# A change to a kernel

A Trainium2 kernel in raw Bass. Each change is traced through the code before it is run; then its result is given, and at the end why.

## The inputs

The reference program's inputs, by name, type and shape:

~~~text
x: float32 [8, 2048, 128]
adj: float32 [8, 2048, 2048]
nodemask: int32 [8, 2048]
L0_gnn_kernel: float32 [128, 128]
L1_gnn_Wr1: float32 [128, 128]
L1_gnn_Wx1: float32 [128, 128]
L1_gnn_b1: float32 [128]
L1_gnn_g1: float32 [128]
L1_gnn_be1: float32 [128]
L1_gnn_Wr2: float32 [128, 128]
L1_gnn_Wx2: float32 [128, 128]
L1_gnn_b2: float32 [128]
L1_gnn_g2: float32 [128]
L1_gnn_be2: float32 [128]
L1_gnn_Wr3: float32 [128, 128]
L1_gnn_Wx3: float32 [128, 128]
L1_gnn_b3: float32 [128]
L1_gnn_g3: float32 [128]
L1_gnn_be3: float32 [128]
L1_gnn_Wl: float32 [384, 128]
L1_gnn_bl: float32 [128]
~~~

## The kernel

This version passes the check below. Parts that the changes do not touch are left out, as marked.

~~~python
import concourse.bass as bass
from concourse import mybir
from contextlib import ExitStack
ALU = mybir.AluOpType
ACT = mybir.ActivationFunctionType
AX = mybir.AxisListType
F32 = mybir.dt.float32
F16 = mybir.dt.float16
U8 = mybir.dt.uint8
I8 = mybir.dt.int8
I32 = mybir.dt.int32
P = 128
ROUND2 = 1.5 * 2.0 ** 24
CODE = 8192.0
def row(buf, gp, q, lo, hi):
    return buf[:, bass.ds(gp * 2 + q, 1), lo:hi].rearrange("p a c -> p (a c)")
def rows4(t):
    return t[:].rearrange("p (a c) -> p a c", a=4)
def over_columns(t, n, width=P):
    return t.rearrange("p (g o) -> p g o", o=1).broadcast_to([P, n, width])
def over_blocks(t, n):
    return t.rearrange("p (o c) -> p o c", o=1).broadcast_to([P, n, t.shape[1]])
def dilate(nc, adj, adj_t, mask, x, x_diag, params, keep, removed_cols, u_dram, maskv):
    G, N, _ = adj.shape
    NB = N // P
    NQ = N // 512
    HB = NB // 2
    RING = 3
    TRING = 3
    assert G == N // P // 2
    AWAY = 3
    LAG = 2
    with ExitStack() as ctx:
        def sb(name, shape, dt):
            return ctx.enter_context(nc.sbuf_tensor(name, shape, dt))
        def ps(name, shape, dt):
            return ctx.enter_context(nc.psum_tensor(name, shape, dt))
        def sem(name):
            return ctx.enter_context(nc.semaphore(name))
# ... lines 40 to 122 left out
        def dist_count(t):
            return 2 * min(t, (NB - 1) * G) + max(0, t - (NB - 1) * G)
        def half_sums(u):
            return [("sum", u // 2, (u % 2) * HB + j) for j in range(HB)]
        reads = {(-1, 0): [("sign", 0, g) for g in range(G)]}
        for b in range(NB):
# ... lines 129 to 136 left out
        def sign_count(b, g):
            return first_read[b - 1, 0] + g + 1
        def agg_t(h):
            return tile_ring[:, (h + 1) * NB % TRING, :]
        def copies(b):
            cut = b + 1
            return [(i, lo, hi, kept) for i in range(2)
                    for lo, hi, kept in ((i * HB, min(cut, (i + 1) * HB), True), (max(cut, i * HB), (i + 1) * HB, False))
                    if lo < hi]
        def copied(t, half=0):
            b, g = divmod(t, G)
            return (G * sum(len(copies(i)) for i in range(b)) + (g * len(copies(b)) if g else 0)
                    + (sum(c[0] < half for c in copies(b)) if half else 0))
        def join_count(t):
            return max(0, min(t, 2 * G) - G) + 2 * max(0, t - 2 * G)
        def stores(b):
            return sum((i >= 1) + (i + 2 < NB) for i in range(b)) * G
        block = ctx.enter_context(nc.Block())
        def wait(eng, s, value):
            if value > 0:
                eng.wait_ge(s, value)
        @block.sync
        def _(sp):
            sp.dma_start(maski[:], mask).then_inc(mask_in, 16)
            def load_reads(key, some=slice(None)):
                for i, (kind, m, n) in list(enumerate(reads[key]))[some]:
                    t = first_read[key] + i
                    rows, g = (m, n) if kind == "sign" else (n, m)
                    wait(sp, adj_read, t - RING + 1)
                    sp.dma_start(adj_ring[:, t % RING, :], adj[g, rows * P:(rows + 1) * P, :]).then_inc(adj_in[t % RING], 16)
            load_reads((-1, 0))
            sp.dma_start(w0[:], params[:, 0, :]).then_inc(params_in, 16)
            sp.dma_start(diag[:], x_diag).then_inc(params_in, 16)
            for b in range(NB):
                if 1 <= b < NB - 1:
                    sp.wait_ge(cols_stored, 16 * stores(b))
                    wait(sp, joined, join_count(b * G))
                    sp.dma_start(removed_in[(b + 1) % 2][:, :, 0:b * P],
                                 removed_cols[:, (b + 1) * P:(b + 2) * P, 0:b * P].rearrange("g p c -> p g c")
                                 ).then_inc(removed_loaded, 16)
                load_reads((b, 0))
                if b % 2 == 0:
                    wait(sp, u_ready, b // 2)
                    sp.dma_start(xin[:], x[b // 2]).then_inc(x_in, 16)
                for j in range(HB):
                    t = b * HB + j
                    rows = (b % 2) * HB + j
                    wait(sp, tile_used, t - TRING + 1)
                    if rows == 0:
                        wait(sp, w0_done, b // 2 * NQ)
                    sp.dma_start(tile_ring[:, t % TRING, :], adj_t[b // 2, rows * P:(rows + 1) * P, :]).then_inc(tile_in[t % TRING], 16)
                    load_reads((b, 1), slice(j, j + 1))
        @block.gpsimd
        def _(pool):
            nc.gpsimd.memset(ident[:], 0.0).then_inc(consts, 1)
            nc.gpsimd.memset(above[:], 1.0).then_inc(consts, 1)
            nc.gpsimd.memset(ones[:], 1.0).then_inc(consts, 1)
            nc.gpsimd.memset(onesf[:], 1.0).then_inc(consts, 1)
            pool.wait_ge(consts, 4)
            nc.gpsimd.affine_select(out=ident[:], in_=ident[:], compare_op=ALU.not_equal, fill=1.0, base=0,
                                    pattern=[[-1, P]], channel_multiplier=1).then_inc(consts, 1)
            nc.gpsimd.affine_select(out=above[:], in_=above[:], compare_op=ALU.is_gt, fill=0.0, base=0,
                                    pattern=[[1, P]], channel_multiplier=-1).then_inc(consts, 1)
            def store_own(b):
                lo = b * P
                pool.wait_ge(own_kept, b + 1)
                pool.dma_start(keep[:, lo:lo + P, lo:lo + P].rearrange("g p c -> p g c"), keep_own[:]).then_inc(own_stored, 16)
            for b in range(NB):
# ... lines 205 to 207 left out
                for g in range(G):
                    t = b * G + g
                    pool.wait_ge(aways, t + 1)
                    nc.gpsimd.tensor_copy(own_gone[:, g, :], away[:, t % AWAY, lo:lo + P]).then_inc(own_saved, 1)
                    if b >= 1:
                        r = t - G
                        pool.wait_ge(joined, join_count(t + 1))
                        wait(pool, rows_stored[r % 2], 16 * (r // 2))
                        nc.gpsimd.tensor_scalar(keep_row[:, r % 2, 0:lo], away[:, t % AWAY, 0:lo], -1.0, 1.0,
                                                ALU.mult, ALU.add).then_inc(rows_ready, 1)
                        pool.wait_ge(rows_ready, r + 1)
                        pool.dma_start(keep[g, lo:lo + P, 0:lo], keep_row[:, r % 2, 0:lo]).then_inc(rows_stored[r % 2], 16)
                    if g == 0 and b % 2 == 0:
# ... lines 221 to 223 left out
                        wait(pool, u_stored, 16 * h)
                        nc.gpsimd.tensor_tensor(ybuf[:], xin[:], over_columns(dinv[:, h, :], NB), ALU.mult).then_inc(y_ready, 1)
                    t = b * HB + g
                    rows = (b % 2) * HB + g
                    pool.wait_ge(tile_in[t % TRING], 16 * (t // TRING + 1))
                    own_cols = tile_ring[:, t % TRING, rows * P:(rows + 1) * P]
                    nc.gpsimd.affine_select(out=own_cols, in_=own_cols, compare_op=ALU.not_equal, fill=1.0, base=0,
                                            pattern=[[-1, P]], channel_multiplier=1).then_inc(tile_ready, 1)
                h = b // 2
                if b % 2 == 1:
                    pool.wait_ge(relu_ready, (h + 1) * NB)
                    nc.gpsimd.tensor_tensor(ybuf[:], ybuf[:], xin[:], ALU.add).then_inc(u_ready, 1)
                    pool.wait_ge(u_ready, h + 1)
                    pool.dma_start(u_dram[h], ybuf[:]).then_inc(u_stored, 16)
# ... lines 238 to 243 left out
        def _(act):
# ... lines 245 to 260 left out
            for b in range(NB):
# ... lines 262 to 267 left out
                W = (b + 1) * P
# ... lines 269 to 312 left out
            def turn_own(b):
                pe.wait_ge(own_ready, b + 1)
                for g in range(G):
                    mm = pe.transpose(turned_own[:, g, :], own[b % 2][:, g, :], ident[:])
                mm.then_inc(own_turned, 1)
# ... lines 318 to 368 left out
        def _(dve):
            steps = [0]
            def then(ins):
                steps[0] += 1
                ins.then_inc(step, 1)
                dve.wait_ge(step, steps[0])
            def begin(ins):
                steps[0] += 1
                ins.then_inc(step, 1)
# ... lines 378 to 387 left out
            def bc(t):
                return over_columns(t[:], G)
            def scan(g, cols, m, start):
                width = cols.stop - cols.start
                v.tensor_tensor_scan(rank[:, g, cols], ones[:].broadcast_to([P, width]), m[:, g, cols], start,
                                     ALU.mult, ALU.add).then_inc(step, 1)
                steps[0] += 1
            def own_cols(b):
                dve.wait_ge(adj_read, sign_count(b, G - 1))
                v.tensor_copy(own[b % 2][:], member[b % 2][:, :, b * P:(b + 1) * P]).then_inc(own_ready, 1)
            def take_out(b, g):
                if b >= 2:
                    before = slice(0, (b - 1) * P)
                    m = member[b % 2]
                    dve.wait_ge(removed_loaded, 16 * (b - 1))
                    v.tensor_tensor(m[:, g, before], m[:, g, before], removed_in[b % 2][:, g, before], ALU.is_gt).then_inc(lower, 1)
            def first_ranks(b, g):
                wait(dve, aways, (b - 1) * G + g + 1)
                scan(g, slice(b * P, N), member[b % 2], 0.0)
                if b >= 2:
                    dve.wait_ge(lower, (b - 2) * G + g + 1)
                    scan(g, slice(0, (b - 1) * P), member[b % 2], 0.0)
            def keep_own_cols(b):
                dve.wait_ge(cols_ready, copied((b + 1) * G))
                dve.wait_ge(own_saved, (b + 1) * G)
                wait(dve, own_stored, 16 * b)
                v.scalar_tensor_tensor(keep_own[:], own_gone[:], 0.0, cols_out[:, b, :, :], ALU.is_equal,
                                       ALU.mult).then_inc(own_kept, 1)
# ... lines 416 to 418 left out
            for b in range(NB):
# ... lines 420 to 447 left out
                with dve.While(lambda: dve.snap(still) != 0):
                    done = dve.snap(rounds)
                    K = 13
                    k = [0]
                    def start(ins):
                        k[0] += 1
                        ins.then_inc(in_round, 1)
                    def link(ins):
                        start(ins)
                        dve.wait_ge(in_round, done * K + k[0])
# ... lines 458 to 529 left out
def passes(nc, adj_t, params, keep_dram, u_dram, maskv, x1_dram, r_dram, out):
    G, N, _ = adj_t.shape
    NB = N // P
    NQ = N // 512
    RING = 7
    KRING = 6
    PASSES = 3
    DELAY = 4
    DVE_DEG = (1, 4, 7, 10, 13)
    LAST = PASSES * G
    with ExitStack() as ctx:
        def sb(name, shape, dt=F32):
            return ctx.enter_context(nc.sbuf_tensor(name, shape, dt))
        def sem(name):
            return ctx.enter_context(nc.semaphore(name))
        ring = sb("ring", [P, RING, N])
        keep = sb("keep", [P, KRING, N], U8)
        y = sb("y", [P, G, NB, P])
        hbuf = [sb(f"hbuf{i}", [P, NB, P]) for i in range(2)]
        h_t = [sb(f"h_t{i}", [P, NB, P]) for i in range(2)]
        agg_t = sb("agg_t2", [P, N])
        obuf = sb("obuf", [P, NB, P])
        x1_buf = sb("x1_buf", [P, NB, P])
        deg_pool = [y[:, i].rearrange("p a c -> p (a c)") for i in (0, 1)]
        deg_dve = [y[:, i].rearrange("p a c -> p (a c)") for i in (2, 3)]
        w = sb("w", [P, 19, P])
        ident = sb("identf", [P, P])
        ones = sb("ones_f", [P, P])
        sums = sb("sums", [P, 2, 512])
        gain = sb("gain", [P, P])
        shift = sb("shift", [P, P])
        mean = sb("mean", [P, P])
        var = sb("var", [P, P])
        gain_col = sb("gain_col", [P, 1])
        shift_col = sb("shift_col", [P, 1])
        deg_inv = sb("deg_inv", [P, G, NB])
        mask2 = sb("mask2", [P, NB, G])
        ln_neg_mean = sb("ln_neg_mean", [P, NB])
        share = (obuf, x1_buf)
        centred_sq = [ring[:, i, :] for i in range(2)]
        ln_var = sb("ln_var", [P, NB])
        ln_scale = sb("ln_scale", [P, NB])
        ln_bias = sb("ln_bias", [P, NB])
        squares = sb("squares", [P, NB])
        norm = sb("norm", [P, NB])
        acc = [ctx.enter_context(nc.psum_tensor(f"acc2{i}", [P, 512], F32)) for i in range(NQ)]
        pe_a = [ctx.enter_context(nc.psum_tensor(f"pe_a{i}", [P, 512], F32)) for i in range(2)]
        pe_x = [ctx.enter_context(nc.psum_tensor(f"pe_x{i}", [P, 512], F32)) for i in range(2)]
        bias_row = [w[:, i, :] for i in (2, 5, 8)]
        gains = [w[:, i, :] for i in (9, 15, 17)]
        shifts = [w[:, i, :] for i in (10, 16, 18)]
        bl = w[:, 11, :]
        consts = sem("c_consts")
        params_in = sem("c_params_in")
        h_in = [sem(f"h_in{i}") for i in range(2)]
        tile_in = [sem(f"c_tile_in{i}") for i in range(RING)]
        keep_in = [sem(f"keep_in{i}") for i in range(KRING // 2)]
        masked = sem("masked")
        deg_added_pool = sem("deg_added_pool")
        deg_added_dve = sem("deg_added_dve")
        deg_done = sem("deg_done")
        deg_read = sem("deg_read")
        step = sem("c_step")
        pool_step = sem("c_pool_step")
        act_step = sem("c_act_step")
        summed = sem("summed")
        bn_var = sem("bn_var")
        bn_root = sem("bn_root")
        bn_ready = sem("bn_ready")
        bn_turned = sem("bn_turned")
        bn_cols = sem("bn_cols")
        ln_mean_ready = sem("ln_mean_ready")
        ln_squared = sem("ln_squared")
        ln_var_ready = sem("ln_var_ready")
        ln_root = sem("ln_root")
        ln_scale_ready = sem("ln_scale_ready")
        ln_done = sem("ln_done")
        share_taken = sem("share_taken")
        share_added = sem("share_added")
        centred = sem("centred")
        squares_ready = sem("squares_ready")
        squares_added = sem("squares_added")
        x1_stored = [sem(f"x1_stored{i}") for i in range(2)]
        x1_in = sem("x1_in")
        x1_added = sem("x1_added")
        h_ready = sem("h_ready")
        h_turned = sem("h_turned")
        h_t_ready = sem("h_t_ready")
        y_done = sem("y_done")
        y_read = sem("y_read")
        tile_used = sem("c_tile_used")
        agg_ready = sem("c_agg_ready")
        out_done = sem("out_done")
        out_read = sem("out_read")
        out_ready = sem("out_ready")
        norm_root = sem("norm_root")
        norm_ready = sem("norm_ready")
        r_ready = sem("r_ready")
        r_squared = sem("r_squared")
        r_summed = sem("r_summed")
        r_stored = sem("r_stored")
        out_scaled = sem("out_scaled")
        out_stored = sem("out_stored")
        block = ctx.enter_context(nc.Block())
        def wait(eng, s, value):
            if value > 0:
                eng.wait_ge(s, value)
        def deg_count(t, by_dve):
            return sum((i % NB in DVE_DEG) == by_dve for i in range(min(t, G * NB)))
        def tile(t):
            return ring[:, t % RING, :]
        def r_squares(n):
            return x1_buf[:].rearrange("p a c -> p (a c)") if n < 2 * G else agg_t[:]
        @block.sync
        def _(sp):
            sp.dma_start(w[:], params[:, 1:20, :]).then_inc(params_in, 16)
            for n in range(LAST):
                g = n % G
                for j in range(NB):
                    t = n * NB + j
                    rows = slice(j * P, (j + 1) * P)
                    wait(sp, tile_used, t - RING + 1)
                    wait(sp, deg_added_pool, deg_count(t - RING + 1, False))
                    wait(sp, deg_added_dve, deg_count(t - RING + 1, True))
                    sp.dma_start(tile(t), adj_t[g, rows, :]).then_inc(tile_in[t % RING], 16)
                    if j % 2 == 0:
                        wait(sp, masked, t - KRING + 2)
                        sp.dma_start(keep[:, t % KRING:t % KRING + 2, :],
                                     keep_dram[g, j * P:(j + 2) * P, :].rearrange("(a p) c -> p a c", p=P)
                                     ).then_inc(keep_in[t // 2 % (KRING // 2)], 16)
                    if j == 5 and n >= 2 * G:
                        wait(sp, x1_added, g)
                        if g == 0:
                            sp.wait_ge(r_summed, 2 * 2 * G * NQ)
                            for i in range(2):
                                sp.wait_ge(x1_stored[i], 16 * G // 2)
                        sp.dma_start(x1_buf[:], x1_dram[g]).then_inc(x1_in, 16)
        @block.gpsimd
        def _(pool):
            nc.gpsimd.memset(ident[:], 0.0).then_inc(consts, 1)
            nc.gpsimd.memset(ones[:], 1.0).then_inc(consts, 1)
            pool.wait_ge(consts, 2)
            nc.gpsimd.affine_select(out=ident[:], in_=ident[:], compare_op=ALU.not_equal, fill=1.0, base=0,
                                    pattern=[[-1, P]], channel_multiplier=1).then_inc(consts, 1)
            steps = [0]
            def then(ins):
                steps[0] += 1
                ins.then_inc(pool_step, 1)
                pool.wait_ge(pool_step, steps[0])
            def add_sums(n, q):
                if q == 0:
                    pool.wait_ge(r_ready, (n + 1) * NB)
                    pool.wait_ge(r_squared, n + 1)
                cols = slice(512 * q, 512 * q + 512)
                r = obuf[:, 4 * q:4 * q + 4, :].rearrange("p a c -> p (a c)")
                nc.gpsimd.tensor_tensor(sums[:, 0, :], sums[:, 0, :], r, ALU.add).then_inc(r_summed, 1)
                nc.gpsimd.tensor_tensor(sums[:, 1, :], sums[:, 1, :], r_squares(n)[:, cols], ALU.add).then_inc(r_summed, 1)
                pool.wait_ge(r_summed, 2 * (n * NQ + q + 1))
            for n in range(LAST):
                p, g = divmod(n, G)
                if g == 0:
                    wait(pool, summed, p)
                    then(nc.gpsimd.memset(sums[:], 0.0))
                for j in range(NB):
                    t = n * NB + j
                    if p == 0 and j not in DVE_DEG:
                        pool.wait_ge(masked, t + 1)
                        if j == 0:
                            wait(pool, deg_done, n - 1)
                            nc.gpsimd.tensor_copy(deg_pool[n % 2], tile(t)).then_inc(deg_added_pool, 1)
                        else:
                            pool.wait_ge(deg_added_pool, deg_count(t, False))
                            nc.gpsimd.tensor_tensor(deg_pool[n % 2], deg_pool[n % 2], tile(t), ALU.add).then_inc(deg_added_pool, 1)
                    if g > 0 and 10 <= j < 10 + NQ:
                        add_sums(n - 1, j - 10)
                if g == G - 1:
                    for q in range(NQ):
                        add_sums(n, q)
            for g in range(G):
                pool.wait_ge(ln_scale_ready, G + g + 1)
                nc.gpsimd.tensor_tensor(y[:, g], y[:, g], over_columns(ln_scale[:], NB), ALU.mult).then_inc(out_scaled, 1)
                pool.wait_ge(out_scaled, g + 1)
                pool.dma_start(out[g], y[:, g]).then_inc(out_stored, 16)
            pool.wait_ge(out_stored, 16 * G)
        @block.scalar
        def _(act):
            steps = [0]
            def load_h(n):
                wait(act, tile_used, min(n - 1, LAST) * NB)
                wait(act, h_turned, (n - 1) * NQ)
                if n >= 2:
                    act.wait_ge(x1_stored[n % 2], 16 * min(n // 2, G // 2))
                if n >= G:
                    act.wait_ge(r_stored, 16 * (n - G + 1))
                src = u_dram if n < G else r_dram
                act.dma_start(hbuf[n % 2][:], src[n % G]).then_inc(h_in[n % 2], 16)
            def turn(n):
                for q in range(NQ):
                    act.wait_ge(h_turned, n * NQ + q + 1)
                    if q == 0 and n >= 2:
                        act.wait_ge(out_done, min(n - 1, LAST) * NQ)
                        wait(act, y_done, (n - 1 - G) * NQ)
                    src = rows4(pe_a[q % 2])
                    dst = h_t[n % 2][:, 4 * q:4 * q + 4, :]
                    if n < LAST:
                        nc.scalar.activation(dst, src, ACT.Copy).then_inc(h_t_ready, 1)
                    else:
                        nc.scalar.activation(dst, src, ACT.Identity, scale=gain_col[:], bias=shift_col[:]).then_inc(h_t_ready, 1)
            def ln_squares(n):
                act.wait_ge(ln_mean_ready, n + 1)
                wait(act, r_summed, 2 * (n - 2) * NQ)
                for i in range(NB):
                    nc.scalar.activation(x1_buf[:, i, :], hbuf[n % 2][:, i, :], ACT.Square, bias=ln_neg_mean[:, i:i + 1],
                                         accum_out=ln_var[:, i:i + 1]).then_inc(ln_squared, 1)
                act.wait_ge(ln_var_ready, n + 1)
                nc.scalar.activation(ln_scale[:], ln_var[:], ACT.Sqrt).then_inc(ln_root, 1)
            def ln_apply(n):
                act.wait_ge(ln_scale_ready, n + 1)
                for i in range(NB):
                    nc.scalar.activation(hbuf[n % 2][:, i, :], hbuf[n % 2][:, i, :], ACT.Identity, scale=ln_scale[:, i:i + 1],
                                         bias=ln_bias[:, i:i + 1]).then_inc(ln_done, 1)
                store_x1(n)
            def store_x1(n):
                act.wait_ge(ln_done, (n + 1) * NB)
                act.dma_start(x1_dram[n], hbuf[n % 2][:]).then_inc(x1_stored[n % 2], 16)
            def norm_squares(n):
                act.wait_ge(out_ready, n + 1)
                act.wait_ge(out_done, (n + 1) * NQ)
                for i in range(NB):
                    nc.scalar.activation(agg_t[:, i * P:(i + 1) * P], obuf[:, i, :], ACT.Square,
                                         accum_out=squares[:, i:i + 1]).then_inc(act_step, 1)
                steps[0] += NB
                act.wait_ge(act_step, steps[0])
                nc.scalar.activation(norm[:], squares[:], ACT.Sqrt).then_inc(norm_root, 1)
            def norm_apply(n):
                act.wait_ge(norm_ready, n + 1)
                for i in range(NB):
                    nc.scalar.activation(obuf[:, i, :], obuf[:, i, :], ACT.Relu, scale=norm[:, i:i + 1]).then_inc(r_ready, 1)
                act.wait_ge(r_ready, (n + 1) * NB)
                act.dma_start(r_dram[n % G], obuf[:]).then_inc(r_stored, 16)
                nc.scalar.activation(r_squares(n), obuf[:].rearrange("p a c -> p (a c)"), ACT.Square).then_inc(r_squared, 1)
            def bn(p):
                act.wait_ge(bn_var, p)
                nc.scalar.activation(var[:], var[:], ACT.Sqrt).then_inc(bn_root, 1)
            load_h(0)
            load_h(1)
            ln_squares(0)
            ln_apply(0)
            turn(0)
            for n in range(LAST):
                p, g = divmod(n, G)
                if g == 0 and p > 0:
                    bn(p)
                    turn(n)
                if p == 0 and g + 1 < G:
                    ln_squares(n + 1)
                if g > 0:
                    norm_squares(n - 1)
                if g > 0:
                    norm_apply(n - 1)
                if p == 0 and g + 1 < G:
                    ln_apply(n + 1)
                act.wait_ge(tile_used, (n + 1) * NB)
                if n > 2 * G:
                    act.wait_ge(r_summed, 2 * n * NQ)
                for q in range(NQ):
                    nc.scalar.activation(agg_t[:, 512 * q:512 * q + 512], acc[q][:], ACT.Copy).then_inc(agg_ready, 1)
                load_h(n + 2)
                if g + 1 < G:
                    turn(n + 1)
                if g == G - 1:
                    norm_squares(n)
                    norm_apply(n)
            bn(PASSES)
            act.wait_ge(bn_cols, 1)
            def take_share(g):
                if g == 0:
                    act.wait_ge(x1_added, G)
                    act.wait_ge(r_stored, 16 * LAST)
                    act.wait_ge(r_summed, 2 * LAST * NQ)
                if g >= 2:
                    act.wait_ge(share_added, g - 1)
                for i in range(NB):
                    q, a = divmod(i, 4)
                    if a == 0:
                        act.wait_ge(y_done, (2 * G + g) * NQ + q + 1)
                    nc.scalar.activation(share[g % 2][:, i, :], pe_x[q % 2][:, a * P:(a + 1) * P], ACT.Copy,
                                         scale=mask2[:, i, g:g + 1]).then_inc(share_taken, 1)
            def root(g):
                act.wait_ge(ln_var_ready, G + g + 1)
                nc.scalar.activation(ln_scale[:], ln_var[:], ACT.Sqrt).then_inc(ln_root, 1)
            turn(LAST)
            take_share(0)
            load_h(LAST + 2)
            turn(LAST + 1)
            for g in range(G):
                if g + 1 < G:
                    take_share(g + 1)
                if g + 3 < G:
                    load_h(LAST + g + 3)
                if g + 2 < G:
                    turn(LAST + g + 2)
                act.wait_ge(centred, g + 1)
                wait(act, squares_added, g - 1)
                nc.scalar.activation(centred_sq[g % 2], y[:, g].rearrange("p a c -> p (a c)"), ACT.Square).then_inc(squares_ready, 1)
                if g > 0:
                    root(g - 1)
            root(G - 1)
            for i in range(2):
                act.wait_ge(x1_stored[i], 16 * G // 2)
        @block.tensor
        def _(pe):
            pe.wait_ge(consts, 3)
            pe.wait_ge(params_in, 16)
            def batch_sums(p):
                pe.wait_ge(r_summed, 2 * p * G * NQ)
                pe.wait_ge(out_read, p * G * NQ)
                for i in range(2):
                    for a in range(4):
                        mm = pe.matmul(pe_x[0][:, i * P:(i + 1) * P], ones[:], sums[:, i, a * P:(a + 1) * P],
                                       start=(a == 0), stop=(a == 3))
                mm.then_inc(summed, 1)
            def turn_h(n):
                if n < G:
                    pe.wait_ge(ln_done, (n + 1) * NB)
                elif n < LAST:
                    pe.wait_ge(h_ready, n - G + 1)
                else:
                    pe.wait_ge(h_in[n % 2], 16 * (n // 2 + 1))
                for q in range(NQ):
                    wait(pe, h_t_ready, n * NQ + q - 1)
                    wait(pe, out_read, min(n if n % G == 0 else n - 1, LAST) * NQ)
                    for a in range(4):
                        mm = pe.transpose(pe_a[q % 2][:, a * P:(a + 1) * P], hbuf[n % 2][:, 4 * q + a, :], ident[:])
                    mm.then_inc(h_turned, 1)
            def wl_share(n):
                wl = w[:, 12 + n // G - 1, :]
                m = n - G
                for q in range(NQ):
                    pe.wait_ge(h_t_ready, n * NQ + q + 1)
                    wait(pe, y_read, min(m * NQ + q - 1, 2 * G * NQ))
                    if n >= LAST:
                        wait(pe, share_taken, 4 * ((n - LAST) * NQ + q - 1))
                    for a in range(4):
                        mm = pe.matmul(pe_x[q % 2][:, a * P:(a + 1) * P], h_t[n % 2][:, 4 * q + a, :], wl, start=True, stop=True)
                    mm.then_inc(y_done, 1)
            def degrees(n):
                pe.wait_ge(deg_added_pool, deg_count((n + 1) * NB, False))
                pe.wait_ge(deg_added_dve, deg_count((n + 1) * NB, True))
                wait(pe, out_read, n * NQ)
                pe.wait_ge(h_t_ready, min(n + 2, G) * NQ)
                for i in range(NB):
                    cols = slice(i * P, (i + 1) * P)
                    pe.matmul(pe_x[0][:, i:i + 1], deg_pool[n % 2][:, cols], ones[:, 0:1], start=True, stop=False)
                    mm = pe.matmul(pe_x[0][:, i:i + 1], deg_dve[n % 2][:, cols], ones[:, 0:1], start=False, stop=True)
                mm.then_inc(deg_done, 1)
                pe.wait_ge(deg_read, n + 1)
            def output(n, ahead):
                p = n // G
                wr, wx = w[:, 3 * p, :], w[:, 3 * p + 1, :]
                if p == 0:
                    degrees(n)
                pe.wait_ge(h_t_ready, ahead * NQ)
                wait(pe, y_read, (ahead - G) * NQ)
                for q in range(NQ):
                    pe.wait_ge(agg_ready, n * NQ + q + 1)
                    wait(pe, out_read, n * NQ + q - 1)
                    for a in range(4):
                        i = 4 * q + a
                        cols = slice(a * P, (a + 1) * P)
                        pe.matmul(pe_a[q % 2][:, cols], agg_t[:, i * P:(i + 1) * P], wr, start=True, stop=True)
                        mm = pe.matmul(pe_x[q % 2][:, cols], h_t[n % 2][:, i, :], wx, start=True, stop=True)
                    mm.then_inc(out_done, 1)
            turn_h(0)
            for n in range(LAST):
                p, g = divmod(n, G)
                if g == 0 and p > 0:
                    batch_sums(p)
                    turn_h(n)
                    wl_share(n)
                wait(pe, agg_ready, n * NQ)
                for j in range(NB):
                    t = n * NB + j
                    if j == DELAY and g > 0 and p == 0:
                        output(n - 1, n + 1)
                    pe.wait_ge(masked, t + 1)
                    for q in range(NQ):
                        mm = pe.matmul(acc[q][:], hbuf[n % 2][:, j, :], ring[:, t % RING, 512 * q:512 * q + 512],
                                       start=(j == 0), stop=(j == NB - 1))
                    mm.then_inc(tile_used, 1)
                if g + 1 < G:
                    turn_h(n + 1)
                    if p > 0:
                        wl_share(n + 1)
                if g == G - 1:
                    output(n, n + 1)
                elif p > 0:
                    output(n, n + 2)
            batch_sums(PASSES)
            pe.wait_ge(bn_ready, PASSES)
            pe.transpose(pe_x[1][:, 0:P], gain[:], ident[:])
            pe.transpose(pe_x[1][:, P:2 * P], shift[:], ident[:]).then_inc(bn_turned, 1)
            pe.wait_ge(bn_cols, 1)
            turn_h(LAST)
            for g in range(G):
                wl_share(LAST + g)
                if g + 1 < G:
                    turn_h(LAST + g + 1)
        @block.vector
        def _(dve):
            v = nc.vector
            steps = [0]
            def then(ins):
                steps[0] += 1
                ins.then_inc(step, 1)
                dve.wait_ge(step, steps[0])
            done = [0]
# ... lines 947 to 960 left out
            def ln_mean(k):
                if k < G:
                    dve.wait_ge(h_in[k % 2], 16 * (k // 2 + 1))
                    src = hbuf[k % 2][:]
                else:
                    src = y[:, k - G]
                wait(dve, ln_done, min(k, G) * NB)
                then(v.tensor_reduce(ln_neg_mean[:], src, AX.X, ALU.add))
                v.tensor_scalar(ln_neg_mean[:], ln_neg_mean[:], -1.0 / P, None, ALU.mult).then_inc(ln_mean_ready, 1)
            def ln_variance(k):
                if k < G:
                    dve.wait_ge(ln_squared, (k + 1) * NB)
                v.tensor_scalar(ln_var[:], ln_var[:], 1.0 / P, 1e-5, ALU.mult, ALU.add).then_inc(ln_var_ready, 1)
            def ln_scales(k):
                dve.wait_ge(ln_root, k + 1)
                if k >= G:
                    v.reciprocal(ln_scale[:], ln_scale[:]).then_inc(ln_scale_ready, 1)
                    return
                then(v.reciprocal(ln_scale[:], ln_scale[:]))
                v.tensor_tensor(ln_bias[:], ln_neg_mean[:], ln_scale[:], ALU.mult).then_inc(ln_scale_ready, 1)
            def batch_norm(p):
                M = 1.0 / (G * N)
                dve.wait_ge(summed, p)
                then(v.tensor_scalar(mean[:], pe_x[0][:, 0:P], M, None, ALU.mult))
                then(v.tensor_tensor(gain[:], mean[:], mean[:], ALU.mult))
                then(v.scalar_tensor_tensor(var[:], pe_x[0][:, P:2 * P], M, gain[:], ALU.mult, ALU.subtract))
                then(v.tensor_scalar(var[:], var[:], 0.0, None, ALU.max))
                v.tensor_scalar(var[:], var[:], 1e-5, None, ALU.add).then_inc(bn_var, 1)
                dve.wait_ge(bn_root, p)
                then(v.reciprocal(gain[:], var[:]))
                then(v.tensor_tensor(gain[:], gain[:], gains[p - 1], ALU.mult))
                then(v.tensor_tensor(shift[:], mean[:], gain[:], ALU.mult))
                v.tensor_tensor(shift[:], shifts[p - 1], shift[:], ALU.subtract).then_inc(bn_ready, 1)
                dve.wait_ge(bn_ready, p)
            def normalize(n):
                dve.wait_ge(h_in[n % 2], 16 * (n // 2 + 1))
                h = hbuf[n % 2]
                then(v.tensor_tensor(h[:], h[:], over_blocks(gain[:], NB), ALU.mult))
                v.tensor_tensor(h[:], h[:], over_blocks(shift[:], NB), ALU.add).then_inc(h_ready, 1)
            def add_y(n):
                p, g = divmod(n, G)
                m = n - G
                for q in range(NQ):
                    dve.wait_ge(y_done, m * NQ + q + 1)
                    yq = y[:, g, 4 * q:4 * q + 4, :]
                    if p == 1:
                        v.tensor_copy(yq, rows4(pe_x[q % 2])).then_inc(y_read, 1)
                    else:
                        v.tensor_tensor(yq, yq, rows4(pe_x[q % 2]), ALU.add).then_inc(y_read, 1)
            def add_x1(n):
                g = n % G
                yg = y[:, g]
                dve.wait_ge(y_read, (n - G + 1) * NQ)
                then(v.tensor_tensor(yg, yg, over_columns(maskv[:, :, g], NB), ALU.mult))
                then(v.tensor_tensor(yg, yg, over_blocks(bl, NB), ALU.add))
                then(v.tensor_tensor(yg, yg, over_columns(maskv[:, :, g], NB), ALU.mult))
                dve.wait_ge(x1_in, 16 * (g + 1))
                v.tensor_tensor(yg, yg, x1_buf[:], ALU.add).then_inc(x1_added, 1)
            def read_out(n):
                g = n % G
                wait(dve, r_stored, 16 * n)
                wait(dve, r_summed, 2 * n * NQ)
                wait(dve, r_squared, n)
                for q in range(NQ):
                    dve.wait_ge(out_done, n * NQ + q + 1)
                    o = obuf[:, 4 * q:4 * q + 4, :]
                    then(v.tensor_tensor(o, rows4(pe_a[q % 2]), over_columns(deg_inv[:, g, 4 * q:4 * q + 4], 4), ALU.mult))
                    v.tensor_tensor(o, o, rows4(pe_x[q % 2]), ALU.add).then_inc(out_read, 1)
                dve.wait_ge(out_read, (n + 1) * NQ)
                v.tensor_tensor(obuf[:], obuf[:], over_blocks(bias_row[n // G], NB), ALU.add).then_inc(out_ready, 1)
            def norm_scale(n):
                dve.wait_ge(norm_root, n + 1)
                then(v.tensor_scalar(norm[:], norm[:], 1e-12, None, ALU.max))
                then(v.reciprocal(norm[:], norm[:]))
                v.tensor_tensor(norm[:], norm[:], maskv[:, :, n % G], ALU.mult).then_inc(norm_ready, 1)
            def degree(n):
                dve.wait_ge(deg_done, n + 1)
                v.tensor_scalar(deg_inv[:, n, :], pe_x[0][:, 0:NB], 1.0, None, ALU.max).then_inc(deg_read, 1)
                dve.wait_ge(deg_read, n + 1)
                then(v.reciprocal(deg_inv[:, n, :], deg_inv[:, n, :]))
            dve.wait_ge(params_in, 16)
            then(v.tensor_tensor(mask2[:], maskv[:], maskv[:], ALU.mult))
            ln_mean(0)
            mask_until(1)
            ln_variance(0)
            mask_until(2)
            ln_scales(0)
            for n in range(LAST):
                p, g = divmod(n, G)
                first = n * NB
                if g == 0 and p > 0:
                    batch_norm(p)
                    normalize(n)
                    add_y(n)
                if p == 0:
                    if g + 1 < G:
                        ln_mean(n + 1)
                    mask_until(first + DELAY + 2)
                    if g > 0:
                        degree(n - 1)
                        read_out(n - 1)
                    if g + 1 < G:
                        ln_variance(n + 1)
                        mask_until(first + 8)
                        ln_scales(n + 1)
                    mask_until(first + 9)
                    if g > 0:
                        norm_scale(n - 1)
                else:
                    mask_until(first + 5)
                    if g > 0:
                        norm_scale(n - 1)
                    mask_until(first + 7)
                    if g + 1 < G:
                        normalize(n + 1)
                mask_until(first + 12)
                if p == PASSES - 1:
                    add_x1(n)
                mask_until(first + NB + 2)
                if g + 1 < G and p > 0:
                    add_y(n + 1)
                if g == G - 1 or p > 0:
                    if p == 0:
                        degree(n)
                    read_out(n)
                if g == G - 1:
                    norm_scale(n)
            batch_norm(PASSES)
            dve.wait_ge(bn_turned, 1)
            then(v.tensor_copy(gain_col[:], pe_x[1][:, 0:1]))
            v.tensor_copy(shift_col[:], pe_x[1][:, P:P + 1]).then_inc(bn_cols, 1)
            for g in range(G + 1):
                if g < G:
                    yg = y[:, g]
                    dve.wait_ge(share_taken, NB * (g + 1))
                    v.tensor_tensor(yg, yg, share[g % 2][:], ALU.add).then_inc(share_added, 1)
                    dve.wait_ge(share_added, g + 1)
                if g >= 2:
                    ln_scales(G + g - 2)
                if g < G:
                    ln_mean(G + g)
                    dve.wait_ge(ln_mean_ready, G + g + 1)
                    v.tensor_tensor(yg, yg, over_columns(ln_neg_mean[:], NB), ALU.add).then_inc(centred, 1)
                if g >= 1:
                    dve.wait_ge(squares_ready, g)
                    wait(dve, ln_scale_ready, G + g - 1)
                    v.tensor_reduce(ln_var[:], centred_sq[(g - 1) % 2].rearrange("p (a c) -> p a c", c=P), AX.X,
                                    ALU.add).then_inc(squares_added, 1)
                    dve.wait_ge(squares_added, g)
                    wait(dve, out_scaled, g - 1)
                    ln_variance(G + g - 1)
            ln_scales(2 * G - 1)
def program(nc, adj, adj_t, mask, x, x_diag, params, out):
    G, N, _ = adj.shape
    NB = N // P
    def scratch(name, shape, dt):
        return nc.dram_tensor(name, shape, dt).ap()
    keep_dram = scratch("keep_dram", (G, N, N), U8)
    removed_cols = scratch("removed_cols", (G, N, N), U8)
    u_dram = scratch("u_dram", (G, P, NB, P), F32)
    x1_dram = scratch("x1_dram", (G, P, NB, P), F32)
    r_dram = scratch("r_dram", (G, P, NB, P), F32)
    with ExitStack() as ctx:
        maskv = ctx.enter_context(nc.sbuf_tensor("maskv", [P, NB, G], F32))
        dilate(nc, adj, adj_t, mask, x, x_diag, params, keep_dram, removed_cols, u_dram, maskv)
        passes(nc, adj_t, params, keep_dram, u_dram, maskv, x1_dram, r_dram, out)
def kernel(**inputs):
    import numpy as _np
    import concourse.bacc as _bacc
    from concourse import mybir as _mybir
    from concourse.bass_utils import run_bass_kernel_spmd as _run
    adj, x, mask = (_np.asarray(inputs[n]) for n in ("adj", "x", "nodemask"))
    G, N, D = x.shape
    NB = N // P
    def weight(name):
        return _np.asarray(inputs[name]).reshape(-1, P, D)
    def spread(name):
        return _np.broadcast_to(_np.asarray(inputs["L1_gnn_" + name]), (1, P, D))
    params = _np.concatenate(
        [weight("L0_gnn_kernel"), weight("L1_gnn_Wr1"), weight("L1_gnn_Wx1"), spread("b1"),
         weight("L1_gnn_Wr2"), weight("L1_gnn_Wx2"), spread("b2"), weight("L1_gnn_Wr3"), weight("L1_gnn_Wx3"),
         spread("b3"), spread("g1"), spread("be1"), spread("bl"), weight("L1_gnn_Wl"),
         spread("g2"), spread("be2"), spread("g3"), spread("be3")]).transpose(1, 0, 2)
    laid_out = {
        "adj": adj,
        "adj_t": adj.transpose(0, 2, 1),
        "mask": mask.reshape(G, NB, P).transpose(2, 1, 0),
        "x": x.reshape(G, NB, P, D).transpose(0, 2, 1, 3),
        "x_diag": _np.diagonal(adj, axis1=1, axis2=2).reshape(G, NB, P).transpose(2, 0, 1),
        "params": params,
    }
    nc = _bacc.Bacc("TRN2", target_bir_lowering=False, num_devices=1)
    arrays, args = {}, []
    for name, a in laid_out.items():
        a = _np.ascontiguousarray(a)
        arrays[f"in_{name}_dram"] = a
        args.append(nc.dram_tensor(f"in_{name}_dram", a.shape, _mybir.dt.from_np(a.dtype), kind="ExternalInput").ap())
    args.append(nc.dram_tensor("out_dram", (G, P, NB, D), F32, kind="ExternalOutput").ap())
    program(nc, *args)
    r = _run(nc, [arrays], core_ids=[0])
    return r.results[0]["out_dram"].transpose(0, 2, 1, 3).reshape(G, N, D)
~~~

## The check

Each version is built for the chip and then run in the instruction-level simulator with its race detector on. The run must end, and the outputs must be finite and agree with the reference within bounds. A version can fail by a data race, a semaphore race, a deadlock, NaN or inf, wrong values, a read of memory that it has not written, or a refusal by the build. The simulator fills memory that was never written with NaN and refuses most reads of bytes that still belong to an earlier tile.

## Change 1, to the kernel above

~~~diff
--- before.py
+++ after.py
@@ -627,6 +627,7 @@
         r_ready = sem("r_ready")
         r_squared = sem("r_squared")
         r_summed = sem("r_summed")
+        squares_summed = sem("squares_summed")
         r_stored = sem("r_stored")
         out_scaled = sem("out_scaled")
         out_stored = sem("out_stored")
@@ -661,6 +662,7 @@
                         wait(sp, x1_added, g)
                         if g == 0:
                             sp.wait_ge(r_summed, 2 * 2 * G * NQ)
+                            sp.wait_ge(squares_summed, 2 * NQ)
                             for i in range(2):
                                 sp.wait_ge(x1_stored[i], 16 * G // 2)
                         sp.dma_start(x1_buf[:], x1_dram[g]).then_inc(x1_in, 16)
@@ -679,9 +681,14 @@
             def add_sums(n, q):
                 if q == 0:
                     pool.wait_ge(r_ready, (n + 1) * NB)
-                    pool.wait_ge(r_squared, n + 1)
+                    if n % G < G - 1:
+                        pool.wait_ge(r_squared, n + 1)
                 cols = slice(512 * q, 512 * q + 512)
                 r = obuf[:, 4 * q:4 * q + 4, :].rearrange("p a c -> p (a c)")
+                if n % G == G - 1:
+                    nc.gpsimd.tensor_tensor(sums[:, 0, :], sums[:, 0, :], r, ALU.add).then_inc(r_summed, 2)
+                    pool.wait_ge(r_summed, 2 * (n * NQ + q + 1))
+                    return
                 nc.gpsimd.tensor_tensor(sums[:, 0, :], sums[:, 0, :], r, ALU.add).then_inc(r_summed, 1)
                 nc.gpsimd.tensor_tensor(sums[:, 1, :], sums[:, 1, :], r_squares(n)[:, cols], ALU.add).then_inc(r_summed, 1)
                 pool.wait_ge(r_summed, 2 * (n * NQ + q + 1))
@@ -843,6 +850,7 @@
             pe.wait_ge(params_in, 16)
             def batch_sums(p):
                 pe.wait_ge(r_summed, 2 * p * G * NQ)
+                pe.wait_ge(squares_summed, p * NQ)
                 pe.wait_ge(out_read, p * G * NQ)
                 for i in range(2):
                     for a in range(4):
@@ -1085,6 +1093,11 @@
                     read_out(n)
                 if g == G - 1:
                     norm_scale(n)
+                    dve.wait_ge(r_squared, n + 1)
+                    for q in range(NQ):
+                        v.tensor_tensor(sums[:, 1, :], sums[:, 1, :], r_squares(n)[:, 512 * q:512 * q + 512],
+                                        ALU.add).then_inc(squares_summed, 1)
+                        dve.wait_ge(squares_summed, p * NQ + q + 1)
             batch_norm(PASSES)
             dve.wait_ge(bn_turned, 1)
             then(v.tensor_copy(gain_col[:], pe_x[1][:, 0:1]))
~~~

### Trace

1. The hunks, in order.
 - Hunk 1 adds a semaphore `squares_summed`.
 - Hunk 2 adds `sp.wait_ge(squares_summed, 2 * NQ)` before the first `x1_buf` load, at n = 2G.
 - Hunk 3: for the last graph of a pass, Pool's `add_sums` drops the `r_squared` wait, adds only to `sums[:, 0, :]`, and increments `r_summed` by 2.
 - Hunk 4 adds `pe.wait_ge(squares_summed, p * NQ)` in `batch_sums`.
 - Hunk 5 makes DVE, after `norm_scale(n)` at g == G-1, wait for `r_squared` and add `r_squares(n)` into `sums[:, 1, :]` in NQ parts.

2. Sizes. `DVE_DEG` reaches 13 and `10 <= j < 10 + NQ` must fit within NB, which is consistent with N = 2048: NB = 16, G = 8, NQ = 4, LAST = 24. These figures are used below. In any case G = N/256 and NQ = N/512, so G is at least 2.

3. Does `r_summed` keep its totals? Graphs 0 to 6 give 2 per q, so 8 each, 56 in all. Graph 7 starts at 56, and each q adds 2 in one instruction: 58, 60, 62, 64. Its own wait is `2 * (n * NQ + q + 1)` = 2·(28+q+1) = 58 to 64. At n = 23 it runs from 184 to 192, and `take_share` waits for 2·24·4 = 192. The totals agree, and every wait printed is even.

4. Is an increment of 2 on a compute instruction legal? The Trainium skill's overview lists compute semaphores as incrementing by 1, in contrast to 16 for DMA. It names no refusal of another amount, and no printed line asserts one. Nothing printed closes this, so it remains a residual risk rather than a traced failure.

5. Who writes `sums[:, 1, :]` before DVE adds to it? Pool writes it by memset at g == 0 and by the adds for graphs up to n-1. DVE has run `read_out(n)` earlier in the same trip, with `wait(dve, r_summed, 2 * n * NQ)`. For n = 7 that is 56, which needs both increments of all q of graph 6. Graph 7 cannot supply any of those increments, because its `add_sums` waits for `r_ready` at 8·16 = 128, and ACT's relu on graph 7 follows `read_out(7)`. So all Pool adds into half 1 have landed, and the memset before them also. For n = 15 the wait is 120, and for n = 23 it is 184, by the same reasoning.

6. Can Pool and DVE touch the same bytes during the last graph? Pool's branch touches only `sums[:, 0, :]` and `obuf`, then returns. DVE touches only `sums[:, 1, :]` and `r_squares(n)`. The halves are disjoint, 2 KiB each per partition. The shared port pair between the two engines costs time, not ordering.

7. DVE's own chain: each q adds `squares_summed` by 1 and waits for `p * NQ + q + 1`: 1 to 4, then 5 to 8, then 9 to 12. Each q is the same accumulator, and the wait comes before the next read, so the same-engine read-after-write is closed. DVE is the only incrementer, so no other increment can satisfy these waits.

8. Is `r_squares(n)` written before DVE reads it? `dve.wait_ge(r_squared, n + 1)` needs 8, 16 and 24. ACT gives one per `norm_apply`, so graph n's Square has finished. For n = 7 and 15 the source is `x1_buf`; for n = 23 it is `agg_t`. The slice 512q to 512q+512 covers 2048 columns in both.

9. PE reads both halves. `batch_sums(p)` waits for `r_summed` at 64p and `squares_summed` at 4p, both needing the complete pass. Next pass's Pool memset waits for `summed` ≥ p, which PE raises only after those matmuls. Since PE waited for DVE's adds, the memset cannot overtake them either. There is no memset after pass 2.

10. Which later writers of `x1_buf` relied on `r_summed` to show that the squares had been read?
 - ACT's `norm_apply(8)` rewrites it. It follows `norm_ready(9)`, from DVE after `batch_norm(1)`, and DVE passed its squares waits before that. Closed through DVE.
 - The `x1_dram` load at n = 16, j = 5 now waits for `squares_summed` at 8, the count after graph 15, as well as `r_summed` at 128. Closed.
 - `ln_squares` runs only for graphs 1 to 7, and waits at most for `2 * (7 - 2) * 4`, with no special graph below it.

11. Later writers of `agg_t`: in pass 2 ACT waits for `r_summed` at `2 * n * NQ` for n = 17 to 23, covering graphs up to 22, which still use Pool's two adds. Graph 23's squares are read by DVE, and no printed line writes `agg_t` after `norm_apply(23)`.

12. Pool no longer waits for `r_squared` on the last graph, so does `r_summed` still protect `obuf`? Pool reads `obuf` while ACT's Square also reads it; `r_ready` at (n+1)·16 has confirmed the relu writes. The next `read_out` waits for `r_summed`, `r_squared` and `r_stored` separately. At the end, `take_share(0)` rewrites `obuf` after `r_summed` 192. The Square's read of `obuf` was formerly implied by that count. It is now reached by `act.wait_ge(bn_cols, 1)`, which DVE raises after its wait for `r_squared` at 24. The order survives by that other route.

13. Can the new waits form a cycle? DVE waits for `r_squared` n+1 after issuing `norm_scale(n)`. ACT at g == G-1 needs only `out_ready`, `out_done`, `norm_ready` and its own `act_step` and `r_ready` to run `norm_squares(n)` and `norm_apply(n)`; all of these are already given. PE waits in `batch_sums`, but ACT's tail of graph n does not need PE's next pass.

14. The sync wait at n = 16, j = 5: tiles 256 to 261 have been issued by then. DVE's `mask_until(first + NB + 2)` for n = 15 has bound 258, so if it masks below that bound it needs tiles up to 257. The body of `mask_until` is left out. The existing `r_summed` 128 wait there already needs `norm_scale(15)`, after the same call; the new one adds only ACT's Square and four DVE adds. No cycle appears.

15. Legality: DVE's operands are SBUF fp32, [128, 512], all starting at partition 0, so there is no cross-quadrant input. One more semaphore in `passes` brings it to roughly 60 to 70, against the skill's 256 per NeuronCore. There is no new memory. Values: the same terms are added in the same graph order in fp32.

16. Forecast. The riskiest access is DVE's read-modify-write of `sums[:, 1, :]`, closed before it by `wait(dve, r_summed, 2 * n * NQ)` in `read_out` and after it by `pe.wait_ge(squares_summed, p * NQ)`. The reuse of `x1_buf` is closed by the new sync wait. The increment by 2 is the only point that nothing printed settles. The version should pass.

Verdict before the run: it passes the check (chance of passing: 88 in 100).

### Result

The version passed the check.

## Why change 1 passed

A near version failed with a data race:

~~~text
RaceCondition: Single-core race (core 0)
WRITE(x1_buf) without proper synchronization with prior op READ(x1_buf) which is DVE instruction #2795, but this WRITE is only synchronized with DVE instructions through #2794. The current op is SDMA packets on HWDGE queue of SP (qSPDynamicHW) engines 0,1,2,3,4,5,6,7,8,9,10,11,12,13,14,15 (#803 on engine 0).
Prior Instruction I-23701 : DVE TensorTensor wait:S[r_squared]>=16 out=[dt.float32@sums_set+512:[[1024, 128], [1, 512]]] in=[dt.float32@sums_set+512:[[1024, 128], [1, 512]], dt.float32@x1_buf_set:[[2048, 128], [1, 512]]] op=AluOpType.add  update:S[squares_summed]++1
[cut]
~~~

From that version to this one:

~~~diff
--- before.py
+++ after.py
@@ -663,4 +663,5 @@
                         if g == 0:
                             sp.wait_ge(r_summed, 2 * 2 * G * NQ)
+                            sp.wait_ge(squares_summed, 2 * NQ)
                             for i in range(2):
                                 sp.wait_ge(x1_stored[i], 16 * G // 2)
~~~

The place most easily broken is the reuse of `x1_buf`. In the kernel before the change, Pool read the squares of graph 15 and counted that read in `r_summed`, so `sp.wait_ge(r_summed, 2 * 2 * G * NQ)` (128) also protected those bytes. Now Pool adds 2 per block without reading the squares, and DVE reads them, counting in `squares_summed`. So 128 no longer says that `x1_buf` has been read.

The near version lacked only `sp.wait_ge(squares_summed, 2 * NQ)`. Its message names the pair: SP's DMA write of `x1_buf`, the load from `x1_dram` at n = 16, against DVE #2795 (I-23701). That instruction waits for `r_squared` >= 16, so n = 15, and reads 512 columns of `x1_buf` into `sums`. The write was ordered with DVE only through #2794. The added wait needs 8, reached only after the fourth add of graph 15, so all its reads precede the load.

The rule, from the code and the message: a count covers a compute instruction's read only if the completion of the reader, or of a later compute instruction of the same engine, raises it, or if it is raised after something that waited for that completion (as `norm_ready` is for `norm_apply(8)` in step 10). Elsewhere `sums[:, 1, :]` is held by `wait(dve, r_summed, 2 * n * NQ)` before DVE adds and `pe.wait_ge(squares_summed, p * NQ)` after.

The trace in hindsight. Step 10 decided it: the load "now waits for `squares_summed` at 8, the count after graph 15", exactly what the near version lacked. One slip, also in step 10: "`ln_squares` runs only for graphs 1 to 7"; it runs for 0 to 7, since `ln_squares(0)` is called before the loop. Its wait there is skipped, and the maximum of 40 stands.

Step 14 rested partly on the left-out `mask_until`; the pass settles that no deadlock occurred. Step 4's doubt about an increment of 2 is settled for the build and simulator. The Trainium skill's overview says compute semaphores increment by 1; the chip was not run. The message's row of 2048 for `x1_buf` agrees with step 2's size.

To carry over. When a read moves to another engine with its own semaphore, find every later writer of the buffer read, DMA loads included, and check that each is now ordered after the new reader, by its count or through a chain of waits, and not only after the old one.
